# A change to a kernel

A Trainium2 kernel in raw Bass. Each change is traced through the code before it is run; then its result is given, and at the end why.

## The inputs

From the reference program:

~~~python
kernel_name = 'mk_audio_tower_d1_tok_audfeat256_r4_9af0e5'
~~~

The reference program's inputs, by name, type and shape:

~~~text
x: float32 [128, 125, 64]
L0_tok_w: float32 [5, 1, 64]
L0_tok_b: float32 [64]
L0_tok_gamma: float32 [64]
L0_tok_beta: float32 [64]
L0_tok_alpha: float32 [64]
L0_attn_A_log: float32 [16]
L0_attn_D_param: float32 [64]
L0_attn_scale: float32 [64]
L0_attn_W_dt: float32 [64, 64]
L0_attn_b_dt: float32 [64]
L0_attn_W_B: float32 [16, 64]
L0_attn_b_B: float32 [16]
L0_attn_W_C: float32 [16, 64]
L0_attn_b_C: float32 [16]
L0_ffn_Wr: float32 [64, 64]
L0_ffn_br: float32 [64]
L0_ffn_W1: float32 [64, 64, 128]
L0_ffn_b1: float32 [64, 128]
L0_ffn_W2: float32 [64, 128, 64]
L0_ffn_b2: float32 [64, 64]
~~~

## The kernel

This version passes the check below. Parts that the changes do not touch are left out, as marked.

~~~python
from contextlib import ExitStack
import concourse.bass as bass
from concourse import mybir
F32 = mybir.dt.float32
I32 = mybir.dt.int32
U32 = mybir.dt.uint32
ALU = mybir.AluOpType
ACT = mybir.ActivationFunctionType
ET = mybir.EngineType
AX_X = mybir.AxisListType.X
P = 128
T_IN = 125
C = 64
TAPS = 5
L = 63
GL = 7
NG = L // GL
CHUNKS = 3
GPC = NG // CHUNKS
CL = GL * GPC
SL = 16
NSL = -(-L // SL)
PL = 8
NPL = -(-L // PL)
PUT = 3
N = 16
S = L + 1
DC = 16
NDC = C // DC
U = DC * S
BANK = 512
E = 64
HID = 128
TOK = P * L
ROW = 68
TILES = L + E - 1
PAIRS = TILES // 2
UNIT = 4
UNITS = -(-PAIRS // UNIT)
UROWS = 2 * UNIT * P
CUTS = (0, 1, 4, NG)
EPS_GN = 0.001
EPS_LN = 1e-05
DT_MIN = 1e-19
DT_RESTART = 1e18
NPROJ = C + 2 * N
H_CR, HCP_CR, ADD_CR, G_CR, H2_CR = 4, 2, 2, 1, 1
RING = 4
WRING = 7
YRING = 4
WROW = HID + C + 1
OUT = 3 * C
CQ = -(-L // 8)
IDS = 32
def slab(n):
    return slice(SL * n, min(SL * (n + 1), L))
def unit_of(n):
    return (n // PAIRS) * UNITS + (n % PAIRS) // UNIT
def pool_upto(k):
    return k + 1 - dve_upto(k)
class Chain:
    def __init__(self, eng, sem, at=0):
        self.eng, self.sem, self.at = eng, sem, at
    def link(self, ins):
        ins.then_inc(self.sem, 1)
        self.at = self.at + 1
        self.eng.wait_ge(self.sem, self.at)
def build(nc, x, w, b, gamma, beta, alpha, A_log, D_param, scale, W_dt, b_dt, W_B, b_B, W_C, b_C,
          Wr, br, W1, b1, W2, b2, out):
    sorted_rows = [nc.dram_tensor(f"sorted_rows{k}", (UNITS * UROWS, C), F32, kind="Internal").ap() for k in range(2)]
    expert_out = [nc.dram_tensor(f"expert_out{k}", (UNITS * UROWS, C), F32, kind="Internal").ap() for k in range(2)]
    packed = nc.dram_tensor("packed", (E, P, WROW), F32, kind="Internal").ap()
    with ExitStack() as ctx:
        def sb(name, shape, dt=F32):
            return ctx.enter_context(nc.sbuf_tensor(name, shape, dt))
        def sem(name):
            return ctx.enter_context(nc.semaphore(name))
        XPAIRS = L + 2
        x_w1 = sb("x_w1", [P, XPAIRS * P])
        hg = sb("hg", [P, L, C])
        xp1 = sb("xp1", [P, L, ROW])
        dt_t = sb("dt_t", [P, C * S])
        xt = sb("xt", [P, XPAIRS * P])
        us_lg = sb("us_lg", [P, C * S])
        bc = sb("bc", [P, 2 * N, S])
        w_ring = sb("w_ring", [P, 4, U])
        hh_ring = sb("hh_ring", [P, 5, U])
        ident = sb("ident", [P, P])
# ... lines 89 to 120 left out
        te = sb("te", [1, 2 * P], I32)
# ... lines 122 to 131 left out
        xn = xn_flat[:, 0:(L + 1) * C].rearrange("p (l d) -> p l d", d=C)
        uP = x_w1[:, 0:PUT * PL // 2 * P].rearrange("p (k n) -> p k n", k=PUT)
        mask = [v.rearrange("p (c e l) -> p c e l", c=CHUNKS, l=CL)
                for v in (hh_flat[:, 0:E * L], xt[:, C * S:C * S + E * L])]
        w_flat = w_ring[:, :, :].rearrange("p k n -> p (k n)")
        tmp = w_flat
        tmp3 = tmp.rearrange("p (d s) -> p d s", s=S)
        dt3 = dt.rearrange("p (d s) -> p d s", s=S)
        rank = [v.rearrange("p (c e l) -> p c e l", c=CHUNKS, l=CL) for v in (w_flat[:, 0:E * L], xt[:, 0:E * L])]
        comb = [v.rearrange("p (l e) -> p l e", e=E) for v in (us_lg[:, 0:(L + 1) * E], hh_flat[:, 0:(L + 1) * E])]
        cT = w_flat[:, 0:2 * BANK].rearrange("p (k n) -> p k n", k=2)
        o = WRING * 2 * WROW
        w_in = x_w1[:, 0:o].rearrange("p (k t n) -> p k t n", k=WRING, n=WROW)
        rows_in = x_w1[:, o:o + RING * UNIT * P].rearrange("p (k q n) -> p k q n", k=RING, n=P)
        o += RING * UNIT * P
        xT_e = x_w1[:, o:o + 2 * P].rearrange("p (k n) -> p k n", k=2)
        o += 2 * P
        hT_e = x_w1[:, o:o + 4 * P].rearrange("p (k t n) -> p k t n", k=2, n=P)
        o += 4 * P
        y_e = x_w1[:, o:o + YRING * 2 * C].rearrange("p (k t d) -> p k t d", k=YRING, d=C)
        y1 = xt[:, 0:L * C].rearrange("p (l d) -> p l d", d=C)
        y2 = xt[:, L * C:2 * L * C].rearrange("p (l d) -> p l d", d=C)
        ps = ctx.enter_context(nc.psum_tensor("ps", [P, 8, BANK], F32))
        def banks(a, n):
            return ps[:, a:a + n, :].rearrange("p k n -> p (k n)")
        s_x = [sem(f"s_x{g}") for g in range(NG)]
        s_settled = sem("s_settled")
        s_xready = sem("s_xready")
        s_vecs = sem("s_vecs")
# ... lines 161 to 229 left out
        s_rows = [sem(f"s_rows{k}") for k in range(RING)]
        s_win = [sem(f"s_win{k}") for k in range(WRING)]
        s_rT = sem("s_rT")
        s_rTc = sem("s_rTc")
        s_hid = sem("s_hid")
        s_reluA = sem("s_reluA")
        s_reluB = sem("s_reluB")
        s_yps = sem("s_yps")
        s_yb = sem("s_yb")
        s_st = [sem(f"s_st{k}") for k in range(YRING)]
        s_yl = [[sem(f"s_yl{k}_{g}") for g in range(NG)] for k in range(2)]
        s_comb = sem("s_comb")
        s_cT = sem("s_cT")
        s_cTc = sem("s_cTc")
        s_cb = sem("s_cb")
        s_cbc = sem("s_cbc")
        s_b2 = sem("s_b2")
        s_fin = sem("s_fin")
        s_out = sem("s_out")
        def h_buf(k):
            return hh_ring[:, k % 2, :].rearrange("p (d s) -> p d s", s=S)
        def hc_buf(k):
            return hh_ring[:, 2 + k % 2, :].rearrange("p (d s) -> p d s", s=S)
        def settle(eng):
            eng.sem_inc(s_settled, 1)
        def experts(engine, g):
            return nc.values_load_multi_w_load_instructions(te[0:1, bass.ds(g, IDS)], engines=[engine],
                                                            min_val=0, max_val=E - 1, skip_runtime_bounds_check_because=
                                                            "te is a count of experts, clamped to E - 1")[1]
        block = ctx.enter_context(nc.Block())
        @block.sync
        def _(sp):
            flat = x.rearrange("b t c -> b (t c)")
            cut = [0] + [min((2 * GL * (g + 1) + 2), T_IN) for g in range(NG - 1)] + [T_IN]
            sp.dma_start(wcol[0:C, 0:1], w[4, 0, :].rearrange("(c a) -> c a", a=1)).then_inc(s_wcol, 16)
            for g in range(NG):
                a, z = cut[g] * C, cut[g + 1] * C
                sp.dma_start(x_w1[:, P + a:P + z], flat[:, a:z]).then_inc(s_x[g], 16)
            for v in range(2):
                half = slice(v * C, (v + 1) * C)
                sp.dma_start(wst[0:C, half], W_dt).then_inc(s_wproj, 16)
                sp.dma_start(wst[C:C + N, half], W_B).then_inc(s_wproj, 16)
                sp.dma_start(wst[C + N:NPROJ, half], W_C).then_inc(s_wproj, 16)
            for g in range(NG):
                sp.wait_ge(s_x[g], 16)
                sp.sem_inc(s_xready, 1)
            sp.wait_ge(s_pool, 5)
            for k in range(2):
                sp.dma_start(sorted_rows[k].rearrange("(p j t) r -> p j (t r)", p=P, t=2 * UNIT),
                             pad_rows[:, :].unsqueeze(1).broadcast_to([P, UNITS, 2 * UNIT * C])
                             ).then_inc(s_padw, 16)
            for k in range(2):
                sp.dma_start(expert_out[k].rearrange("(u p t) d -> u p t d", p=P, t=2 * UNIT)[UNITS - 1, :, TILES % (2 * UNIT):, :],
                             pad_rows[:, 0:(2 * UNIT - TILES % (2 * UNIT)) * C].rearrange("p (t d) -> p t d", d=C)
                             ).then_inc(s_padw, 16)
            sp.dma_start(wr[0:C, 0:E], Wr).then_inc(s_moew, 16)
            sp.dma_start(wr[C:C + 1, 0:E], br.rearrange("(a e) -> a e", a=1)).then_inc(s_moew, 16)
            for s in range(2):
                sp.dma_start(packed[:, s * C:(s + 1) * C, 0:HID], W1).then_inc(s_pack, 16)
            sp.dma_start(packed[:, :, HID:HID + C], W2).then_inc(s_pack, 16)
            sp.dma_start(packed[:, :, HID + C:WROW], b1.unsqueeze(2), allow_slow_non_contiguous=True).then_inc(s_pack, 16)
            sp.wait_ge(s_zero, 7)
            for t in range(2):
                sp.dma_start(b2w[t * C:(t + 1) * C, t * C:(t + 1) * C], b2).then_inc(s_b2, 16)
            def load_weights(h, q, es):
                n = h * PAIRS + q
                if n >= WRING:
                    sp.wait_ge(s_yb, n - WRING + 1)
                for t in range(2):
                    sp.dma_start(w_in[:, n % WRING, t, :], packed[bass.ds(es[t], 1), :, :].rearrange("a p n -> (a p) n")
                                 ).then_inc(s_win[n % WRING], 16)
            def load_rows(h, u):
                n = h * UNITS + u
                if n >= RING:
                    g, v = (n - RING) // UNITS, (n - RING) % UNITS
                    sp.wait_ge(s_rT, g * PAIRS + min(UNIT * (v + 1), PAIRS))
                sp.dma_start(rows_in[:, n % RING].rearrange("p q n -> p (q n)"),
                             sorted_rows[h][u * UROWS:(u + 1) * UROWS, :].rearrange("(p t) r -> p (t r)", t=2 * UNIT)
                             ).then_inc(s_rows[n % RING], 16)
            sp.wait_ge(s_pack, 16 * 4)
            sp.wait_ge(s_xT, NG)
            u = 0
            for n in range(2 * PAIRS):
                h, q = n // PAIRS, n % PAIRS
                ahead = min(n - WRING + 2 + 2 * UNIT, 2 * PAIRS - 1)
                while n >= WRING and u <= unit_of(ahead) and (u < UNITS or n >= PAIRS):
                    if u % UNITS == 0:
                        sp.wait_ge(s_disp[u // UNITS], 16 * L)
                    load_rows(u // UNITS, u % UNITS)
                    u = u + 1
                if q == 0:
                    sp.wait_ge(s_tei, h + 1)
                t = 2 * q % IDS
                if t == 0:
                    es = experts(ET.SP, h * P + 2 * q)
                load_weights(h, q, es[t:t + 2])
            for g in range(NG):
                sp.wait_ge(s_fin, g + 1)
                sp.dma_start(out[:, g * GL:(g + 1) * GL, :], hg[:, g * GL:(g + 1) * GL, :]
                             ).then_inc(s_out, 16)
            sp.wait_ge(s_out, 16 * NG)
        @block.gpsimd
        def _(pool):
            ch = Chain(pool, s_pool)
            ch.link(pool.memset(ident[:, :], 0.0))
            ch.link(pool.memset(ident2[:, :], 0.0))
            pool.affine_select(out=ident[:, :], in_=ident[:, :], compare_op=ALU.not_equal, fill=1.0, base=0,
                               pattern=[[-1, P]], channel_multiplier=1).then_inc(s_ident, 1)
            for s in range(2):
# ... lines 339 to 359 left out
            for n in range(NSL):
                m = slab(n)
                pool.wait_ge(s_ln, min(2 * n + 2, NPL))
                pool.tensor_tensor(us3[:, :, 1 + m.start:1 + m.stop], xn[:, m, :].rearrange("p l d -> p d l"),
                                   vecs[:, 5, :].unsqueeze(2).broadcast_to([P, C, m.stop - m.start]), ALU.mult
                                   ).then_inc(s_us, 1)
            up3 = up.rearrange("p (d s) -> p d s", s=S)
            def make_w(c, k):
                if k == 0:
                    pool.wait_ge(s_up, c + 1)
                pool.wait_ge(s_h, c * N + k + 1)
                settle(pool)
                pool.tensor_tensor(w_ring[:, k % 4, :].rearrange("p (d s) -> p d s", s=S),
                                   up3[:, bass.ds(c * DC, DC), :],
                                   bc[:, k:k + 1, :].broadcast_to([P, DC, S]), ALU.mult).then_inc(s_w, 1)
            def chunk(c, last):
                for k in range(N):
                    if k + 2 < N:
                        make_w(c, k + 2)
                    elif not last:
                        make_w(c + 1, k + 2 - N)
                    if not (last and k == N - 1):
                        pool.wait_ge(s_h, c * N + k + 1 + H_CR)
                        pool.wait_ge(s_add, c * (N + 1) + k + ADD_CR)
                        pool.tensor_tensor(hc_buf(k), h_buf(k),
                                           bc[:, N + k:N + k + 1, :].broadcast_to([P, DC, S]),
                                           ALU.mult).then_inc(s_hcp, 1)
            pool.wait_ge(s_bdiv, 1)
            make_w(0, 0)
# ... lines 389 to 391 left out
            with pool.Fori(0, NDC - 1) as c:
                chunk(c, False)
            chunk(NDC - 1, True)
            pool.wait_ge(s_padw, 64)
            for k in range(2):
                for l in range(L):
                    if l % GL == 0:
                        if k == 0:
                            pool.wait_ge(s_ln2, l // GL + 1)
                    if l % GL == 0 and l // GL in CUTS:
                        pool.wait_ge(s_slot, (len(CUTS) - 1) * k + 1 + CUTS.index(l // GL))
                    pool.indirect_dma_start(
                        out=sorted_rows[k], out_offset=bass.IndirectOffsetOnAxis(ap=slot_i[:, k, l:l + 1], axis=0),
                        in_=xp1[:, l, 0:C], in_offset=None).then_inc(s_disp[k], 16)
            for k, y in enumerate((y1, y2)):
                for j in range(YRING):
                    pool.wait_ge(s_st[j], 16 * (((k + 1) * PAIRS + YRING - 1 - j) // YRING))
                for l in range(L):
                    pool.indirect_dma_start(
                        out=y[:, l, :], out_offset=None, in_=expert_out[k],
                        in_offset=bass.IndirectOffsetOnAxis(ap=slot_i[:, k, l:l + 1], axis=0)
                    ).then_inc(s_yl[k][l // GL], 16)
        @block.tensor
        def _(pe):
            def x_transposes(g, k):
                pe.wait_ge(s_xready, g + 1)
                t = banks(2 * k, 2)
                for j in range(GL):
                    last = pe.transpose(t[:, j * P:(j + 1) * P],
                                        x_w1[:, (GL * g + 1 + j) * P:(GL * g + 2 + j) * P], ident[:, :])
                last.then_inc(s_xT, 1)
            def conv(g, k):
                o = ps[:, 6 + [0, 1, 0][k], :]
                for j in range(GL + 2):
                    lo, hi = max(j - 2, 0), min(j, GL - 1)
                    m = lo - (j - 2)
                    last = pe.matmul(o[:, lo * C:(hi + 1) * C], xt[:, (GL * g + j) * P:(GL * g + j + 1) * P],
                                     wconv[:, m:m + hi - lo + 1, :],
                                     start=(j == 0), stop=(j == GL + 1), skip_group_check=True)
                last.then_inc(s_conv, 1)
# ... lines 432 to 436 left out
            for g in range(NG):
                k = g % GPC
                if g < NG - 2:
                    if g > 0:
                        pe.wait_ge(s_xTc, g)
                    x_transposes(g + 2, (k + 2) % 3)
                pe.wait_ge(s_xTc, min(g + 2, NG))
                if g > 0:
                    pe.wait_ge(s_y, g)
                conv(g, k)
            pe.wait_ge(s_wproj, 16 * 6)
            pe.transpose(ps[:, 0, 0:NPROJ], wst[:, :], ident[0:NPROJ, 0:NPROJ]).then_inc(s_wT, 1)
            pe.wait_ge(s_wcat, 2)
            pe.wait_ge(s_zero, 6)
            pe.wait_ge(s_y, NG)
            def project(g):
                pe.wait_ge(s_uTc, g + 1)
                if g >= 2:
                    pe.wait_ge(s_projc, g - 1)
                for j in range(PL // 2):
                    a = NPROJ * 2 * (j % 2)
                    last = pe.matmul(ps[:, 4 + 2 * (g % 2) + j // 2, a:a + 2 * NPROJ], uP[:, g % PUT, j * P:(j + 1) * P],
                                     wcat[:, :], start=True, stop=True)
                last.then_inc(s_proj, 1)
# ... lines 461 to 497 left out
            def logits_of(g):
                pe.wait_ge(s_uTc, NPL + g + 1)
                if g >= 2:
                    pe.wait_ge(s_lgc, g - 1)
                t = banks(4 + 2 * (g % 2), 2)
                for j in range(GL):
                    last = pe.matmul(t[:, j * P:(j + 1) * P], uT[:, g % GPC, j * P:(j + 1) * P], wr[:, :],
                                     start=True, stop=True)
                last.then_inc(s_lg, 1)
            for g in range(NG):
# ... lines 508 to 511 left out
                for j in range(GL):
                    last = pe.transpose(t[0:C + 1, j * P:(j + 1) * P], xp1[:, g * GL + j, 0:C + 1], ident[:, :])
                last.then_inc(s_uT, 1)
                if g > 0:
                    logits_of(g - 1)
            logits_of(NG - 1)
            for k in range(2):
                pe.wait_ge(s_cnt, k + 1)
                pe.wait_ge(s_uTc, NPL + NG)
                pe.matmul(ps[:, 0, 0:E], ones[:, :], small[:, 0, :], start=True, stop=True).then_inc(s_tot, 1)
                pe.matmul(ps[:, 1, 0:E], tri[:, :], small[:, 0, :], start=True, stop=True).then_inc(s_tot, 1)
                pe.wait_ge(s_te, k + 1)
                pe.transpose(ps[0:1, 2, 0:P], tile_e[:, k:k + 1], ident[:, :]).then_inc(s_teT, 1)
            pe.wait_ge(s_tei, 2)
            def rows_T(n):
                u = unit_of(n)
                if n % PAIRS % UNIT == 0:
                    pe.wait_ge(s_rows[u % RING], 16 * (u // RING + 1))
                pe.transpose(ps[:, n % 2, 0:P], rows_in[:, u % RING, n % PAIRS % UNIT, :], ident[:, :]).then_inc(s_rT, 1)
            def hidden(n):
                pe.wait_ge(s_win[n % WRING], 32 * (n // WRING + 1))
                pe.wait_ge(s_rTc, n + 1)
                for t in range(2):
                    last = pe.matmul(ps[:, 2 + 2 * (n % 2) + t, 0:P], w_in[t * C:(t + 1) * C, n % WRING, t, 0:HID],
                                     xT_e[t * C:(t + 1) * C, n % 2, :], start=True, stop=True)
                last.then_inc(s_hid, 1)
            def outputs(n):
                pe.wait_ge(s_reluA, n + 1)
                pe.wait_ge(s_reluB, n + 1)
                if n >= 2:
                    pe.wait_ge(s_yb, n - 1)
                for t in range(2):
                    last = pe.matmul(ps[:, 6 + n % 2, t * OUT:(t + 1) * OUT], hT_e[:, n % 2, t, :],
                                     w_in[:, n % WRING, t, 0:OUT], start=True, stop=True)
                last.then_inc(s_yps, 1)
            rows_T(0)
            rows_T(1)
            hidden(0)
            for n in range(2 * PAIRS):
                if n + 2 < 2 * PAIRS:
                    rows_T(n + 2)
                if n + 1 < 2 * PAIRS:
                    hidden(n + 1)
                outputs(n)
            pe.wait_ge(s_b2, 32)
            pe.wait_ge(s_yb, 2 * PAIRS)
            def bias_of(q):
                pe.wait_ge(s_cTc, q + 1)
                if q >= 2:
                    pe.wait_ge(s_cbc, q - 1)
                for j in range(4):
                    last = pe.matmul(ps[:, 4 + q % 2, j * P:(j + 1) * P], cT[:, q % 2, j * P:(j + 1) * P], b2w[:, :],
                                     start=True, stop=True)
                last.then_inc(s_cb, 1)
            for q in range(CQ):
# ... lines 567 to 569 left out
                for j in range(4):
                    last = pe.transpose(ps[:, q % 2, j * P:(j + 1) * P],
                                        comb[0][:, 8 * q + 2 * j:8 * q + 2 * j + 2, :].rearrange("p l e -> p (l e)"), ident[:, :])
                last.then_inc(s_cT, 1)
                if q > 0:
# ... lines 575 to 577 left out
        def _(act):
# ... lines 579 to 590 left out
            with act.Fori(0, CHUNKS) as c:
                for k in range(GPC):
# ... lines 593 to 595 left out
                    act.activation(xt[:, bass.ds((GL * g + 1) * P, GL * P)], banks(2 * k, 2)[:, 0:GL * P],
                                   ACT.Copy).then_inc(s_xTc, 1)
            act.wait_ge(s_wT, 1)
            act.wait_ge(s_zero, 5)
            for v in range(2):
                half = slice(v * C, (v + 1) * C)
                act.activation(wcat[half, v * NPROJ:(v + 1) * NPROJ], ps[half, 0, 0:NPROJ], ACT.Copy).then_inc(s_wcat, 1)
            act.wait_ge(s_gnvar, 1)
            act.activation(gn[:, 2:3], gn[:, 1:2], ACT.Sqrt, bias=eps[:, 0:1]).then_inc(s_gnsd, 1)
            def deviation(n):
                act.wait_ge(s_var, n + 1)
                act.activation(lsm[:, 4, slab(n)], lsm[:, 3, slab(n)], ACT.Sqrt, scale=1.0 / C, bias=eps[:, 1:2]
                               ).then_inc(s_sd, 1)
            def normalise(g):
                act.wait_ge(s_nm, PL * g // SL + 1)
                for l in range(PL * g, min(PL * (g + 1), L)):
                    last = act.activation(xn[:, l, :], hg[:, l, :], ACT.Identity, scale=lsm[:, 5, l:l + 1],
                                          bias=lsm[:, 6, l:l + 1])
                last.then_inc(s_ln, 1)
            def uP_copy(g):
                act.wait_ge(s_uT, g + 1)
                if g >= PUT:
                    act.wait_ge(s_proj, g - PUT + 1)
                act.activation(uP[:, g % PUT, :], ps[:, g % 2, :], ACT.Copy).then_inc(s_uTc, 1)
            deviation(0)
            for g in range(NPL):
# ... lines 622 to 640 left out
            for t, d in parts:
                act.activation(t, t, ACT.Ln, bias=eps[:, 2:3]).then_inc(s_lnp, 1)
            for c, (t, d) in enumerate(parts):
                act.wait_ge(s_dt, c + 1)
# ... lines 645 to 648 left out
            def sum_out(c):
                act.wait_ge(s_add, (c + 1) * (N + 1) + ADD_CR)
                settle(act)
                act.activation(hg[:, :, bass.ds(c * DC, DC)].rearrange("p l d -> p d l"),
                               banks(0, 2).rearrange("p (d s) -> p d s", s=S)[:, :, 1:S], ACT.Copy
                               ).then_inc(s_h2, 1)
            def skip(c, j):
                d = c * DC + j
                act.activation(hh_ring[:, 4, j * S:(j + 1) * S], us3[:, d, :], ACT.Copy, scale=vecs[:, 4, d:d + 1]
                               ).then_inc(s_skip, 1)
# ... lines 659 to 685 left out
            def std(c):
                span = slice(CL * c, CL * (c + 1))
                act.wait_ge(s_stat, c + 1)
                act.activation(lsm[:, 4, span], lsm[:, 3, span], ACT.Sqrt, scale=1.0 / C, bias=eps[:, 1:2]
                               ).then_inc(s_std, 1)
            def norm(g):
                act.wait_ge(s_nmr, g // GPC + 1)
                for l in range(GL * g, GL * (g + 1)):
                    last = act.activation(xp1[:, l, 0:C], hg[:, l, :], ACT.Identity, scale=lsm[:, 5, l:l + 1],
                                          bias=lsm[:, 6, l:l + 1])
                last.then_inc(s_ln2, 1)
            def uT2_copy(g):
                act.wait_ge(s_uT, NPL + g + 1)
                if g >= GPC:
                    act.wait_ge(s_lg, g - GPC + 1)
                act.activation(uT[:, g % GPC, :], banks(2 * (g % 2), 2)[0:C + 1, 0:GL * P], ACT.Copy
                               ).then_inc(s_uTc, 1)
            def logits_copy(g):
                act.wait_ge(s_lg, g + 1)
                act.activation(logits[:, GL * g:GL * (g + 1), :],
                               banks(4 + 2 * (g % 2), 2)[:, 0:GL * P].rearrange("p (l n) -> p l n", n=P)[:, :, 0:E],
                               ACT.Copy
                               ).then_inc(s_lgc, 1)
            std(0)
# ... lines 710 to 712 left out
                    std(g // GPC + 1)
                if g + 1 < NG:
                    norm(g + 1)
                if g < NG:
                    uT2_copy(g)
                if g > 0:
                    logits_copy(g - 1)
            act.wait_ge(s_ediff, 1)
            act.activation(top[:, 1, :], top[:, 0, :], ACT.Exp).then_inc(s_eexp, 1)
            def xT_copy(n):
                act.wait_ge(s_rT, n + 1)
                act.activation(xT_e[:, n % 2, :], ps[:, n % 2, 0:P], ACT.Copy).then_inc(s_rTc, 1)
            def relu_A(n):
                act.wait_ge(s_hid, n + 1)
                if n >= 2:
                    act.wait_ge(s_yps, n - 1)
                act.activation(hT_e[:, n % 2, 0, :], ps[:, 2 + 2 * (n % 2), 0:P], ACT.Relu,
                               bias=w_in[:, n % WRING, 0, HID + C:WROW]).then_inc(s_reluA, 1)
            def store(n):
                h, q = n // PAIRS, n % PAIRS
                act.wait_ge(s_yb, n + 1)
                rows = expert_out[h].rearrange("(u p t) d -> u p t d", p=P, t=2 * UNIT)
                act.dma_start(rows[q // UNIT, :, 2 * (q % UNIT):2 * (q % UNIT) + 2, :],
                              y_e[:, n % YRING]).then_inc(s_st[n % YRING], 16)
            xT_copy(0)
            xT_copy(1)
            relu_A(0)
            for n in range(2 * PAIRS):
                if n + 2 < 2 * PAIRS:
                    xT_copy(n + 2)
                if n + 1 < 2 * PAIRS:
                    relu_A(n + 1)
                if n > 0:
                    store(n - 1)
            store(2 * PAIRS - 1)
            for q in range(CQ):
                act.wait_ge(s_cT, q + 1)
                if q >= 2:
                    act.wait_ge(s_cb, q - 1)
                act.activation(cT[:, q % 2, :], ps[:, q % 2, :], ACT.Copy).then_inc(s_cTc, 1)
        @block.vector
        def _(dve):
            ch = Chain(dve, s_dve)
            dve.memset(x_w1[:, 0:P], 0.0).then_inc(s_zero, 1)
            dve.memset(xt[:, 0:P], 0.0).then_inc(s_zero, 1)
            dve.memset(xt[:, (L + 1) * P:(L + 2) * P], 0.0).then_inc(s_zero, 1)
            dve.memset(x_w1[:, P + T_IN * C:(L + 2) * P], 0.0).then_inc(s_zero, 1)
            dve.memset(wcat[:, :], 0.0).then_inc(s_zero, 1)
            dve.memset(wr[:, E:P], 0.0).then_inc(s_zero, 1)
# ... lines 762 to 768 left out
            dve.memset(eps[:, 2:3], 1.0).then_inc(s_dve, 1)
            dve.memset(dt.rearrange("p (d s) -> p d s", s=S)[:, :, 0:1], DT_RESTART).then_inc(s_dve, 1)
            dve.memset(bc[:, :, 0:1], 0.0).then_inc(s_dve, 1)
            ch.at = 6
            ch.link(dve.memset(xn[:, L, :], 0.0))
# ... lines 774 to 795 left out
            neg_v, alpha_1 = ps[:, 2:3, 0:C], ps[:, 2:3, C:2 * C]
            dve.tensor_scalar(ps[:, 2, C:2 * C], vecs[:, 3, :], -1.0, None, ALU.add).then_inc(s_dve, 1)
            ch.at = ch.at + 1
            ch.link(dve.tensor_tensor(gn[:, 4:5], gn[:, 0:1], gn[:, 3:4], ALU.mult))
# ... lines 800 to 802 left out
            def group_norm(n):
                m, w = slab(n), slab(n).stop - slab(n).start
                h, t = hg[:, m, :], gtmp[:, n % 2, 0:w, :]
                ch.link(dve.scalar_tensor_tensor(out=h, in0=h_gamma[:, m, :], scalar=gn[:, 3:4],
                                                 in1=neg_v.broadcast_to([P, w, C]), op0=ALU.mult, op1=ALU.subtract))
                if n >= 2:
                    dve.wait_ge(s_hn, n - 1)
                dve.scalar_tensor_tensor(out=t, in0=h, scalar=0.0, in1=alpha_1.broadcast_to([P, w, C]),
                                         op0=ALU.min, op1=ALU.mult).then_inc(s_neg, 1)
            def statistics(n):
                m = slab(n)
# ... lines 814 to 826 left out
            def factors(n):
                m = slab(n)
                dve.wait_ge(s_sd, n + 1)
                ch.link(dve.reciprocal(lsm[:, 5, m], lsm[:, 4, m]))
                dve.scalar_tensor_tensor(out=lsm[:, 6, m], in0=lsm[:, 0, m], scalar=-0.5, in1=lsm[:, 5, m],
                                         op0=ALU.mult, op1=ALU.mult).then_inc(s_nm, 1)
            def projected(g):
                dve.wait_ge(s_proj, g + 1)
                t = ps[:, 4 + 2 * (g % 2):6 + 2 * (g % 2), 0:4 * NPROJ].rearrange("p k (m n) -> p n k m", n=NPROJ)
                cuts = ((0, 2, 4),) if g + 1 < NPL else ((0, 1, 4), (1, 2, 3))
                for i, (k0, k1, w) in enumerate(cuts):
# ... lines 838 to 840 left out
                    dve.tensor_tensor(dt3[:, :, span].rearrange("p n (k m) -> p n k m", m=w), t[:, 0:C, k0:k1, 0:w],
                                      bias[:, 0:C], ALU.add).then_inc(s_dve, 1)
                    ch.at = ch.at + 1
                    last = dve.tensor_tensor(bc[:, :, span].rearrange("p n (k m) -> p n k m", m=w), t[:, C:NPROJ, k0:k1, 0:w],
# ... lines 845 to 849 left out
            def magnitudes(n):
                m = slab(n)
                dve.wait_ge(s_dve, ch.at)
                cols = slice(1 + m.start, 1 + m.stop)
                dve.tensor_scalar(tmp3[:, :, cols].bitcast(U32), dt3[:, :, cols].bitcast(U32), 1, 1,
                                  ALU.logical_shift_left, ALU.logical_shift_right).then_inc(s_abs, 1)
# ... lines 856 to 874 left out
            dve.wait_ge(s_acols, 1)
            dve.tensor_scalar(a_exp[:, 1, :], a_exp[:, 0, :], -1.0, None, ALU.mult).then_inc(s_acols, 1)
            dve.tensor_scalar(a_exp[:, 2, :], a_exp[:, 0, :], -0.5, None, ALU.mult).then_inc(s_acols, 1)
            dve.reciprocal(a_exp[:, 3, :], a_exp[:, 0, :]).then_inc(s_acols, 1)
            dve.wait_ge(s_acols, 4)
            dve.tensor_tensor(bc[:, 0:N, :], bc[:, 0:N, :], a_exp[:, 3, :].unsqueeze(2).broadcast_to([P, N, S]),
                              ALU.mult).then_inc(s_bdiv, 1)
            dve.wait_ge(s_us, NSL)
            ch.link(dve.memset(xp1[:, :, C:C + 1], 1.0))
            parts = [[v[:, c * U:(c + 1) * U] for v in (tmp, dt, up, us_lg)] for c in range(NDC)]
            for c, (t, d, v, u) in enumerate(parts):
                dve.wait_ge(s_lnp, c + 1)
                ch.link(dve.scalar_tensor_tensor(out=d, in0=d, scalar=0.0, in1=t, op0=ALU.max, op1=ALU.add))
                dve.tensor_scalar(d, d, DT_MIN, None, ALU.max).then_inc(s_dt, 1)
            dve.wait_ge(s_dt, NDC)
            for c, (t, d, v, u) in enumerate(parts):
# ... lines 891 to 893 left out
                ch.link(dve.scalar_tensor_tensor(out=r, in0=t, scalar=-2.0, in1=r, op0=ALU.add, op1=ALU.mult))
                dve.tensor_tensor(v, r, u, ALU.mult).then_inc(s_up, 1)
            def times_tanh(i, k):
                wv = w_ring[:, k % 4, :]
                dve.wait_ge(s_w, i + 1)
                dve.wait_ge(s_th, i + 1)
                dve.tensor_tensor(wv, banks(6, 2), wv, ALU.mult).then_inc(s_g, 1)
            def times_c(c, k):
                dve.wait_ge(s_h, c * N + k + 1 + H_CR)
                dve.wait_ge(s_add, c * (N + 1) + k + ADD_CR)
                dve.tensor_tensor(hc_buf(k), h_buf(k), bc[:, N + k:N + k + 1, :].broadcast_to([P, DC, S]),
                                  ALU.mult).then_inc(s_hcv, 1)
            def ssm_chunk(c, last):
                for k in range(N):
# ... lines 908 to 942 left out
            def scales_of(c):
                span = slice(CL * c, CL * (c + 1))
                dve.wait_ge(s_std, c + 1)
                ch.link(dve.reciprocal(lsm[:, 5, span], lsm[:, 4, span]))
                dve.scalar_tensor_tensor(out=lsm[:, 6, span], in0=lsm[:, 0, span], scalar=-0.5, in1=lsm[:, 5, span],
                                         op0=ALU.mult, op1=ALU.mult).then_inc(s_nmr, 1)
            stats_of(0)
            for c in range(CHUNKS):
# ... lines 951 to 956 left out
            def rank_of(k, c):
                span = slice(CL * c, CL * (c + 1))
                ch.link(dve.tensor_copy(top[:, 2 + k, span], mi[:, span, k]))
                m = mask[k][:, c]
                flat = m.rearrange("p e l -> p (e l)")
                iota, other = (iota_e[:, :], flat) if k == 0 else (iota_p, zero_p.broadcast_to([P, E * CL]))
                ch.link(dve.tensor_tensor(m, iota.unsqueeze(2).broadcast_to([P, E, CL]),
                                          top[:, 2 + k:3 + k, span].broadcast_to([P, E, CL]), ALU.is_equal))
                ch.link(dve.tensor_tensor_scan(rank[k][:, c].rearrange("p e l -> p (e l)"), flat, other, 0.0,
                                               ALU.add, ALU.max if k == 0 else ALU.add))
            def choose(c):
                for g in range(GPC * c, GPC * (c + 1)):
                    dve.wait_ge(s_lgc, g + 1)
                    for l in range(GL * g, GL * (g + 1)):
                        dve.max(mx[:, l, :], logits[:, l, :]).then_inc(s_dve, 1)
                    ch.at = ch.at + GL
                    dve.wait_ge(s_dve, ch.at)
                    for l in range(GL * g, GL * (g + 1)):
                        dve.max_index(mi[:, l, :], mx[:, l, :], logits[:, l, :]).then_inc(s_dve, 1)
                    ch.at = ch.at + GL
                dve.wait_ge(s_dve, ch.at)
                rank_of(0, c)
# ... lines 979 to 996 left out
            def place(k):
# ... lines 998 to 1019 left out
                for g in range(NG):
# ... lines 1021 to 1024 left out
                    ch.link(dve.tensor_tensor(r, base_p[:, c].unsqueeze(2).broadcast_to([P, E, GL]),
                                              rank[k][:, c, :, a:a + GL], ALU.add))
                    ch.link(dve.tensor_tensor(m, r, m, ALU.mult))
                    ch.link(dve.tensor_reduce(top[:, 6, span], m.rearrange("p e l -> p l e"), AX_X, ALU.add))
                    if g + 1 in CUTS[1:]:
                        rows_of(k, GL * CUTS[CUTS.index(g + 1) - 1], GL * (g + 1))
                ch.link(dve.tensor_scalar(under, ends, tile_no[:, 0:1], None, ALU.is_le))
                dve.tensor_reduce(tile_e[:, k:k + 1], under, AX_X, ALU.add).then_inc(s_te, 1)
                dve.wait_ge(s_teT, k + 1)
                dve.tensor_scalar(te[:, k * P:(k + 1) * P], ps[0:1, 2, 0:P], float(E - 1), None, ALU.min
                                  ).then_inc(s_tei, 1)
                dve.wait_ge(s_slot, (len(CUTS) - 1) * (k + 1))
            for c in range(CHUNKS):
                choose(c)
            ch.link(dve.tensor_copy(iota_p, iota_e[:, :]))
            ch.link(dve.memset(zero_p, 0.0))
            place(0)
            dve.tensor_tensor(top[:, 0, :], mx[:, :, 1], mx[:, :, 0], ALU.subtract).then_inc(s_ediff, 1)
            for c in range(CHUNKS):
                rank_of(1, c)
            place(1)
            dve.wait_ge(s_eexp, 1)
            ch.link(dve.tensor_scalar(top[:, 4, :], top[:, 1, :], 1.0, None, ALU.add))
            ch.link(dve.reciprocal(top[:, 5, :], top[:, 4, :]))
            ch.link(dve.tensor_tensor(gate2[:, :], top[:, 1, :], top[:, 5, :], ALU.mult))
            def relu_B(n):
                dve.wait_ge(s_hid, n + 1)
                dve.tensor_scalar(hT_e[:, n % 2, 1, :], ps[:, 3 + 2 * (n % 2), 0:P],
                                  w_in[:, n % WRING, 1, HID + C:WROW], 0.0, ALU.add, ALU.max
                                  ).then_inc(s_reluB, 1)
            def y_copy(n):
                k = n % YRING
                if n >= YRING:
                    dve.wait_ge(s_st[k], 16 * (n // YRING))
                dve.wait_ge(s_yps, n + 1)
                dve.tensor_copy(y_e[:, k], ps[:, 6 + n % 2, 0:2 * OUT].rearrange("p (t d) -> p t d", d=OUT)[:, :, OUT - C:OUT]
                                ).then_inc(s_yb, 1)
            relu_B(0)
            for n in range(2 * PAIRS):
                if n + 1 < 2 * PAIRS:
                    relu_B(n + 1)
                y_copy(n)
            gates = (top[:, 5, :], gate2[:, :])
            for k in range(2):
                dve.memset(comb[k][:, L, :], 0.0).then_inc(s_dve, 1)
                ch.at = ch.at + 1
                for l in range(L):
                    last = dve.tensor_scalar(comb[k][:, l, :], iota_e[:, :], top[:, 2 + k, l:l + 1], gates[k][:, l:l + 1],
                                             ALU.is_equal, ALU.mult)
                    last.then_inc(s_dve, 1)
                ch.at = ch.at + L
# ... lines 1076 to 1080 left out
            def gate_rows(k, g):
                span = slice(GL * g, GL * (g + 1))
                y = (y1, y2)[k]
                dve.wait_ge(s_yl[k][g], 16 * GL)
                ch.link(dve.tensor_tensor(y[:, span, :], y[:, span, :],
                                          gates[k][:, span].unsqueeze(2).broadcast_to([P, GL, C]), ALU.mult))
                return dve.tensor_tensor(hg[:, span, :], hg[:, span, :], y[:, span, :], ALU.add)
# ... lines 1088 to 1097 left out
_INS = ["x", "L0_tok_w", "L0_tok_b", "L0_tok_gamma", "L0_tok_beta", "L0_tok_alpha", "L0_attn_A_log",
# ... lines 1099 to 1101 left out
def kernel(**inputs):
# ... lines 1103 to 1108 left out
    for name in _INS:
        a = _np.ascontiguousarray(inputs[name])
        arrays[f"in_{name}"] = a
        args.append(nc.dram_tensor(f"in_{name}", a.shape, _mybir.dt.from_np(a.dtype), kind="ExternalInput").ap())
    args.append(nc.dram_tensor("out_dram", (P, L, C), F32, kind="ExternalOutput").ap())
# ... lines 1114 to 1117 left out
~~~

## The check

Each version is built for the chip and then run in the instruction-level simulator with its race detector on. The run must end, and the outputs must be finite and agree with the reference within bounds. A version can fail by a data race, a semaphore race, a deadlock, NaN or inf, wrong values, a read of memory that it has not written, or a refusal by the build. The simulator fills memory that was never written with NaN and refuses most reads of bytes that still belong to an earlier tile. The race detector takes semaphore waits and drains, with what follows from them, as order. Queue order serves between TensorE's matmuls and transposes, except in the row-tile case below; on another engine it does not order a compute instruction's write after an earlier compute instruction's read, whatever the distance. It also counts as data races, when nothing orders them, two engines on one PSUM bank and 32-partition quadrant, reads included; two matmuls from different row tiles of one tiling mode into one bank and quadrant; and two Pool instructions in which different Q7 cores both read or both write the same 16 partitions, the cores being counted from each operand's start partition. A wait on an engine's compute instruction covers its earlier compute instructions. Most reads of SBUF or PSUM bytes last written under another tensor's name are refused, padding included.

## Change 1, to the kernel above

~~~diff
--- before.py
+++ after.py
@@ -4,6 +4,7 @@
 F32 = mybir.dt.float32
 I32 = mybir.dt.int32
 U32 = mybir.dt.uint32
+U8 = mybir.dt.uint8
 ALU = mybir.AluOpType
 ACT = mybir.ActivationFunctionType
 ET = mybir.EngineType
@@ -46,14 +47,22 @@
 NPROJ = C + 2 * N
 H_CR, HCP_CR, ADD_CR, G_CR, H2_CR = 4, 2, 2, 1, 1
 RING = 4
-WRING = 7
+XRING = 8
+WRING = XRING + 15
 YRING = 4
+STEPS = -(-PAIRS // 2)
 WROW = HID + C + 1
+BLOCK = 4 * P * WROW
 OUT = 3 * C
 CQ = -(-L // 8)
 IDS = 32
 def slab(n):
     return slice(SL * n, min(SL * (n + 1), L))
+def pairs_of(i):
+    h, d = divmod(i, STEPS)
+    return range(h * PAIRS + 2 * d, h * PAIRS + min(2 * d + 2, PAIRS))
+def step_of(n):
+    return n // PAIRS * STEPS + n % PAIRS // 2
 def unit_of(n):
     return (n // PAIRS) * UNITS + (n % PAIRS) // UNIT
 def pool_upto(k):
@@ -140,15 +149,17 @@
         rank = [v.rearrange("p (c e l) -> p c e l", c=CHUNKS, l=CL) for v in (w_flat[:, 0:E * L], xt[:, 0:E * L])]
         comb = [v.rearrange("p (l e) -> p l e", e=E) for v in (us_lg[:, 0:(L + 1) * E], hh_flat[:, 0:(L + 1) * E])]
         cT = w_flat[:, 0:2 * BANK].rearrange("p (k n) -> p k n", k=2)
-        o = WRING * 2 * WROW
-        w_in = x_w1[:, 0:o].rearrange("p (k t n) -> p k t n", k=WRING, n=WROW)
+        o = XRING * 2 * WROW
+        w_places = [v[:, 2 * WROW * k:2 * WROW * (k + 1)].rearrange("p (t n) -> p t n", t=2)
+                    for v, count in ((x_w1, XRING), (dt_t, 10), (bc[:, :, :].rearrange("p n s -> p (n s)"), 5))
+                    for k in range(count)]
         rows_in = x_w1[:, o:o + RING * UNIT * P].rearrange("p (k q n) -> p k q n", k=RING, n=P)
         o += RING * UNIT * P
-        xT_e = x_w1[:, o:o + 2 * P].rearrange("p (k n) -> p k n", k=2)
-        o += 2 * P
-        hT_e = x_w1[:, o:o + 4 * P].rearrange("p (k t n) -> p k t n", k=2, n=P)
+        xT_e = x_w1[:, o:o + 4 * P].rearrange("p (k q n) -> p k q n", k=2, n=P)
         o += 4 * P
-        y_e = x_w1[:, o:o + YRING * 2 * C].rearrange("p (k t d) -> p k t d", k=YRING, d=C)
+        hT_e = x_w1[:, o:o + 8 * P].rearrange("p (k t q n) -> p k t q n", k=2, t=2, n=P)
+        o += 8 * P
+        y_e = x_w1[:, o:o + YRING * 4 * C].rearrange("p (k q t d) -> p k q t d", k=YRING, q=2, d=C)
         y1 = xt[:, 0:L * C].rearrange("p (l d) -> p l d", d=C)
         y2 = xt[:, L * C:2 * L * C].rearrange("p (l d) -> p l d", d=C)
         ps = ctx.enter_context(nc.psum_tensor("ps", [P, 8, BANK], F32))
@@ -250,12 +261,15 @@
             return hh_ring[:, k % 2, :].rearrange("p (d s) -> p d s", s=S)
         def hc_buf(k):
             return hh_ring[:, 2 + k % 2, :].rearrange("p (d s) -> p d s", s=S)
+        def w_of(n):
+            return w_places[n % WRING]
         def settle(eng):
             eng.sem_inc(s_settled, 1)
         def experts(engine, g):
             return nc.values_load_multi_w_load_instructions(te[0:1, bass.ds(g, IDS)], engines=[engine],
-                                                            min_val=0, max_val=E - 1, skip_runtime_bounds_check_because=
-                                                            "te is a count of experts, clamped to E - 1")[1]
+                                                            min_val=0, max_val=(E - 1) * BLOCK,
+                                                            skip_runtime_bounds_check_because="te is a count of experts, "
+                                                            "clamped to E - 1, times the bytes of a block")[1]
         block = ctx.enter_context(nc.Block())
         @block.sync
         def _(sp):
@@ -291,18 +305,20 @@
             sp.wait_ge(s_zero, 7)
             for t in range(2):
                 sp.dma_start(b2w[t * C:(t + 1) * C, t * C:(t + 1) * C], b2).then_inc(s_b2, 16)
+            blocks = packed.rearrange("e p n -> (e p n)").bitcast(U8)
             def load_weights(h, q, es):
                 n = h * PAIRS + q
                 if n >= WRING:
-                    sp.wait_ge(s_yb, n - WRING + 1)
+                    sp.wait_ge(s_yb, step_of(n - WRING) + 1)
                 for t in range(2):
-                    sp.dma_start(w_in[:, n % WRING, t, :], packed[bass.ds(es[t], 1), :, :].rearrange("a p n -> (a p) n")
+                    sp.dma_start(w_of(n)[:, t, :].bitcast(U8),
+                                 blocks[bass.ds(es[t], BLOCK)].rearrange("(p n) -> p n", p=P)
                                  ).then_inc(s_win[n % WRING], 16)
             def load_rows(h, u):
                 n = h * UNITS + u
                 if n >= RING:
                     g, v = (n - RING) // UNITS, (n - RING) % UNITS
-                    sp.wait_ge(s_rT, g * PAIRS + min(UNIT * (v + 1), PAIRS))
+                    sp.wait_ge(s_rT, g * STEPS + UNIT // 2 * (v + 1))
                 sp.dma_start(rows_in[:, n % RING].rearrange("p q n -> p (q n)"),
                              sorted_rows[h][u * UROWS:(u + 1) * UROWS, :].rearrange("(p t) r -> p (t r)", t=2 * UNIT)
                              ).then_inc(s_rows[n % RING], 16)
@@ -323,6 +339,9 @@
                 if t == 0:
                     es = experts(ET.SP, h * P + 2 * q)
                 load_weights(h, q, es[t:t + 2])
+            while u < 2 * UNITS:
+                load_rows(u // UNITS, u % UNITS)
+                u = u + 1
             for g in range(NG):
                 sp.wait_ge(s_fin, g + 1)
                 sp.dma_start(out[:, g * GL:(g + 1) * GL, :], hg[:, g * GL:(g + 1) * GL, :]
@@ -405,7 +424,7 @@
                         in_=xp1[:, l, 0:C], in_offset=None).then_inc(s_disp[k], 16)
             for k, y in enumerate((y1, y2)):
                 for j in range(YRING):
-                    pool.wait_ge(s_st[j], 16 * (((k + 1) * PAIRS + YRING - 1 - j) // YRING))
+                    pool.wait_ge(s_st[j], 16 * (((k + 1) * STEPS + YRING - 1 - j) // YRING))
                 for l in range(L):
                     pool.indirect_dma_start(
                         out=y[:, l, :], out_offset=None, in_=expert_out[k],
@@ -523,38 +542,45 @@
                 pe.wait_ge(s_te, k + 1)
                 pe.transpose(ps[0:1, 2, 0:P], tile_e[:, k:k + 1], ident[:, :]).then_inc(s_teT, 1)
             pe.wait_ge(s_tei, 2)
-            def rows_T(n):
-                u = unit_of(n)
-                if n % PAIRS % UNIT == 0:
-                    pe.wait_ge(s_rows[u % RING], 16 * (u // RING + 1))
-                pe.transpose(ps[:, n % 2, 0:P], rows_in[:, u % RING, n % PAIRS % UNIT, :], ident[:, :]).then_inc(s_rT, 1)
-            def hidden(n):
-                pe.wait_ge(s_win[n % WRING], 32 * (n // WRING + 1))
-                pe.wait_ge(s_rTc, n + 1)
-                for t in range(2):
-                    last = pe.matmul(ps[:, 2 + 2 * (n % 2) + t, 0:P], w_in[t * C:(t + 1) * C, n % WRING, t, 0:HID],
-                                     xT_e[t * C:(t + 1) * C, n % 2, :], start=True, stop=True)
+            def rows_T(i):
+                for j, n in enumerate(pairs_of(i)):
+                    u = unit_of(n)
+                    if n % PAIRS % UNIT == 0:
+                        pe.wait_ge(s_rows[u % RING], 16 * (u // RING + 1))
+                    last = pe.transpose(ps[:, i % 2, j * P:(j + 1) * P], rows_in[:, u % RING, n % PAIRS % UNIT, :],
+                                        ident[:, :])
+                last.then_inc(s_rT, 1)
+            def hidden(i):
+                for n in pairs_of(i):
+                    pe.wait_ge(s_win[n % WRING], 32 * (n // WRING + 1))
+                pe.wait_ge(s_rTc, i + 1)
+                for j, n in enumerate(pairs_of(i)):
+                    for t in range(2):
+                        last = pe.matmul(ps[:, 2 + 2 * (i % 2) + t, j * P:(j + 1) * P],
+                                         w_of(n)[t * C:(t + 1) * C, t, 0:HID],
+                                         xT_e[t * C:(t + 1) * C, i % 2, j, :], start=True, stop=True)
                 last.then_inc(s_hid, 1)
-            def outputs(n):
-                pe.wait_ge(s_reluA, n + 1)
-                pe.wait_ge(s_reluB, n + 1)
-                if n >= 2:
-                    pe.wait_ge(s_yb, n - 1)
-                for t in range(2):
-                    last = pe.matmul(ps[:, 6 + n % 2, t * OUT:(t + 1) * OUT], hT_e[:, n % 2, t, :],
-                                     w_in[:, n % WRING, t, 0:OUT], start=True, stop=True)
+            def outputs(i):
+                pe.wait_ge(s_reluA, i + 1)
+                pe.wait_ge(s_reluB, i + 1)
+                if i >= 1:
+                    pe.wait_ge(s_yb, i)
+                for j, n in enumerate(pairs_of(i)):
+                    for t in range(2):
+                        last = pe.matmul(ps[:, 6 + j, t * OUT:(t + 1) * OUT], hT_e[:, i % 2, t, j, :],
+                                         w_of(n)[:, t, 0:OUT], start=True, stop=True)
                 last.then_inc(s_yps, 1)
             rows_T(0)
             rows_T(1)
             hidden(0)
-            for n in range(2 * PAIRS):
-                if n + 2 < 2 * PAIRS:
-                    rows_T(n + 2)
-                if n + 1 < 2 * PAIRS:
-                    hidden(n + 1)
-                outputs(n)
+            for i in range(2 * STEPS):
+                if i + 2 < 2 * STEPS:
+                    rows_T(i + 2)
+                if i + 1 < 2 * STEPS:
+                    hidden(i + 1)
+                outputs(i)
             pe.wait_ge(s_b2, 32)
-            pe.wait_ge(s_yb, 2 * PAIRS)
+            pe.wait_ge(s_yb, 2 * STEPS)
             def bias_of(q):
                 pe.wait_ge(s_cTc, q + 1)
                 if q >= 2:
@@ -719,32 +745,36 @@
                     logits_copy(g - 1)
             act.wait_ge(s_ediff, 1)
             act.activation(top[:, 1, :], top[:, 0, :], ACT.Exp).then_inc(s_eexp, 1)
-            def xT_copy(n):
-                act.wait_ge(s_rT, n + 1)
-                act.activation(xT_e[:, n % 2, :], ps[:, n % 2, 0:P], ACT.Copy).then_inc(s_rTc, 1)
-            def relu_A(n):
-                act.wait_ge(s_hid, n + 1)
-                if n >= 2:
-                    act.wait_ge(s_yps, n - 1)
-                act.activation(hT_e[:, n % 2, 0, :], ps[:, 2 + 2 * (n % 2), 0:P], ACT.Relu,
-                               bias=w_in[:, n % WRING, 0, HID + C:WROW]).then_inc(s_reluA, 1)
-            def store(n):
-                h, q = n // PAIRS, n % PAIRS
-                act.wait_ge(s_yb, n + 1)
-                rows = expert_out[h].rearrange("(u p t) d -> u p t d", p=P, t=2 * UNIT)
-                act.dma_start(rows[q // UNIT, :, 2 * (q % UNIT):2 * (q % UNIT) + 2, :],
-                              y_e[:, n % YRING]).then_inc(s_st[n % YRING], 16)
+            def xT_copy(i):
+                m = len(pairs_of(i))
+                act.wait_ge(s_rT, i + 1)
+                act.activation(xT_e[:, i % 2, 0:m, :].rearrange("p q n -> p (q n)"), ps[:, i % 2, 0:m * P], ACT.Copy
+                               ).then_inc(s_rTc, 1)
+            def relu_A(i):
+                act.wait_ge(s_hid, i + 1)
+                if i >= 2:
+                    act.wait_ge(s_yps, i - 1)
+                for j, n in enumerate(pairs_of(i)):
+                    last = act.activation(hT_e[:, i % 2, 0, j, :], ps[:, 2 + 2 * (i % 2), j * P:(j + 1) * P], ACT.Relu,
+                                          bias=w_of(n)[:, 0, HID + C:WROW])
+                last.then_inc(s_reluA, 1)
+            def store(i):
+                q, m = pairs_of(i)[0] % PAIRS, len(pairs_of(i))
+                act.wait_ge(s_yb, i + 1)
+                rows = expert_out[i // STEPS].rearrange("(u p t) d -> u p t d", p=P, t=2 * UNIT)
+                act.dma_start(rows[q // UNIT, :, 2 * (q % UNIT):2 * (q % UNIT) + 2 * m, :],
+                              y_e[:, i % YRING, 0:m].rearrange("p q t d -> p (q t) d")).then_inc(s_st[i % YRING], 16)
             xT_copy(0)
             xT_copy(1)
             relu_A(0)
-            for n in range(2 * PAIRS):
-                if n + 2 < 2 * PAIRS:
-                    xT_copy(n + 2)
-                if n + 1 < 2 * PAIRS:
-                    relu_A(n + 1)
-                if n > 0:
-                    store(n - 1)
-            store(2 * PAIRS - 1)
+            for i in range(2 * STEPS):
+                if i + 2 < 2 * STEPS:
+                    xT_copy(i + 2)
+                if i + 1 < 2 * STEPS:
+                    relu_A(i + 1)
+                if i > 0:
+                    store(i - 1)
+            store(2 * STEPS - 1)
             for q in range(CQ):
                 act.wait_ge(s_cT, q + 1)
                 if q >= 2:
@@ -1031,7 +1061,7 @@
                 ch.link(dve.tensor_scalar(under, ends, tile_no[:, 0:1], None, ALU.is_le))
                 dve.tensor_reduce(tile_e[:, k:k + 1], under, AX_X, ALU.add).then_inc(s_te, 1)
                 dve.wait_ge(s_teT, k + 1)
-                dve.tensor_scalar(te[:, k * P:(k + 1) * P], ps[0:1, 2, 0:P], float(E - 1), None, ALU.min
+                dve.tensor_scalar(te[:, k * P:(k + 1) * P], ps[0:1, 2, 0:P], float(E - 1), float(BLOCK), ALU.min, ALU.mult
                                   ).then_inc(s_tei, 1)
                 dve.wait_ge(s_slot, (len(CUTS) - 1) * (k + 1))
             for c in range(CHUNKS):
@@ -1047,23 +1077,25 @@
             ch.link(dve.tensor_scalar(top[:, 4, :], top[:, 1, :], 1.0, None, ALU.add))
             ch.link(dve.reciprocal(top[:, 5, :], top[:, 4, :]))
             ch.link(dve.tensor_tensor(gate2[:, :], top[:, 1, :], top[:, 5, :], ALU.mult))
-            def relu_B(n):
-                dve.wait_ge(s_hid, n + 1)
-                dve.tensor_scalar(hT_e[:, n % 2, 1, :], ps[:, 3 + 2 * (n % 2), 0:P],
-                                  w_in[:, n % WRING, 1, HID + C:WROW], 0.0, ALU.add, ALU.max
-                                  ).then_inc(s_reluB, 1)
-            def y_copy(n):
-                k = n % YRING
-                if n >= YRING:
-                    dve.wait_ge(s_st[k], 16 * (n // YRING))
-                dve.wait_ge(s_yps, n + 1)
-                dve.tensor_copy(y_e[:, k], ps[:, 6 + n % 2, 0:2 * OUT].rearrange("p (t d) -> p t d", d=OUT)[:, :, OUT - C:OUT]
+            def relu_B(i):
+                dve.wait_ge(s_hid, i + 1)
+                for j, n in enumerate(pairs_of(i)):
+                    last = dve.tensor_scalar(hT_e[:, i % 2, 1, j, :], ps[:, 3 + 2 * (i % 2), j * P:(j + 1) * P],
+                                             w_of(n)[:, 1, HID + C:WROW], 0.0, ALU.add, ALU.max)
+                last.then_inc(s_reluB, 1)
+            def y_copy(i):
+                m = len(pairs_of(i))
+                if i >= YRING:
+                    dve.wait_ge(s_st[i % YRING], 16 * (i // YRING))
+                dve.wait_ge(s_yps, i + 1)
+                dve.tensor_copy(y_e[:, i % YRING, 0:m],
+                                ps[:, 6:6 + m, 0:2 * OUT].rearrange("p q (t d) -> p q t d", d=OUT)[:, :, :, OUT - C:OUT]
                                 ).then_inc(s_yb, 1)
             relu_B(0)
-            for n in range(2 * PAIRS):
-                if n + 1 < 2 * PAIRS:
-                    relu_B(n + 1)
-                y_copy(n)
+            for i in range(2 * STEPS):
+                if i + 1 < 2 * STEPS:
+                    relu_B(i + 1)
+                y_copy(i)
             gates = (top[:, 5, :], gate2[:, :])
             for k in range(2):
                 dve.memset(comb[k][:, L, :], 0.0).then_inc(s_dve, 1)
~~~

### Trace

1. The diff, in order.
- Constants: `U8`, `XRING = 8`, `WRING = 23`, `STEPS = 32` (PAIRS is 63), `BLOCK = 4*128*193 = 98816`; helpers `pairs_of`, `step_of`.
- Views: `w_places` over `x_w1` (8), `dt_t` (10), `bc` (5); `xT_e`, `hT_e`, `y_e` doubled in `x_w1`.
- `experts`: maximum 63*BLOCK. SP: byte view `blocks`, waits on `s_yb` and `s_rT` in steps, trailing `load_rows` loop.
- Pool: `s_st` counts by STEPS.
- PE: two pairs per step; `rows_T` in bank i%2, `hidden` in 2..5, `outputs` in 6+j.
- ACT and DVE: copies, relus, stores per step; `te` times BLOCK.

2. Space. `x_w1` has 65*128 = 8320 columns. Weights take 8*386 = 3088, rows reach 5136, `xT_e` 5648, `hT_e` 6672, `y_e` 7696. In `dt_t`, 3860 of 4096; in `bc`, 1930 of 2048. No tensor grows. `s_win` adds 16 semaphores; the printed ones plus roughly one for each of 69 hidden lines give about 150, against the 256 on the core, of which some are reserved.

3. Weight addresses. `te` is min(count, 63) * 98816, at most 6,225,408, below 2^24, so the fp32 datapath gives an exact I32. `blocks` holds 64*98816 = 6,324,224 bytes and the last slice ends exactly there. Source is [128, 772] bytes; destination `w_of(n)[:, t, :].bitcast(U8)` is 193*4 = 772 per partition. Both sides are U8, so there is no cast on the SP queue. `te` reads reach 224+32 = 256, its size.

4. Can a load into `dt_t` or `bc` hit an SSM reader? The first load follows `sp.wait_ge(s_tei, h + 1)`. DVE raises `s_tei` after `dve.wait_ge(s_lgc, g + 1)` for all g, so ACT's earlier dt reads are covered. Pool's reads of `bc` in `make_w` are followed by DVE's `s_w` waits. The consumer of `s_hcp` is in left-out lines; the `s_hcp` count is taken by the state sums that feed `sum_out`, as the names suggest, but those lines are not printed. DVE's own `times_c` precedes `s_tei` on its queue, and the semaphore covers it.

5. Does anything touch `dt_t` or `bc` later? The printed late views are `us_lg`, `hh_flat`, `xt`, `w_flat`, `xp1`, `hg`; none is in those two. Views in lines 89 to 131 are left out, as are parts of place. This remains an unseen risk, not a finding. All printed readers of the slots (`hidden`, relus, `outputs`) follow the DMA through `s_win`, directly or through `s_hid`.

6. Slot reuse. n = 23 rewrites slot 0 after `s_yb` >= step_of(0)+1 = 1. `y_copy(0)` waited for `s_yps`; PE's `outputs(0)` waited for `s_reluA` and `s_reluB`, so both bias reads and both matmuls are finished. n = 86 gives n-23 = 63, step 32, wait 33: pair 63 is indeed in step 32. n = 125 waits step_of(102)+1 = 32+19+1 = 52. `s_win` waits 32*(n//23+1), and the next increment comes only after the previous count was consumed.

7. Does SP starve PE of rows? At n = 23, `ahead` = 10, so units 0 to 2 are loaded before the wait for `s_yb` 1. `outputs(0)` follows `rows_T(2)`, pairs 4 and 5, unit 1: present. At n = 83 the wait is 31; `outputs(30)` follows `rows_T(32)`, pair 63, unit 16; `ahead` = 70 has loaded unit 17. At n = 125 `ahead` = 112, unit 28. Units 29 to 31 come from the new trailing loop. No wait on yb stands among them.

8. Row ring waits. Unit 28 waits g=1, v=8: `s_rT` >= 50, steps to 49, pairs 34 and 35 of half 1, the last of unit 24. PE reaches `rows_T(49)` after `outputs(46)`, needing weights to pair 94, all issued. Unit 31 waits 56, step 55, unit 27: loaded. v=15 in half 0 waits 32, and pair 62 is step 31. No cycle.

9. PSUM banks 0 and 1. `rows_T(i+2)` rewrites bank i%2; `hidden(i)` earlier waited `s_rTc` >= i+1, which is `xT_copy(i)`. `xT_copy(i+2)` rewrites `xT_e[i%2]` after `s_rT` i+3, whose transposes come after `hidden(i)` on PE.

10. Banks 2 to 5. Row tile t goes to bank 2+2*(i%2)+t, so the two row tiles never share a bank. j=0 and j=1 share a bank but only one row tile; the second start clears bits, and neither group accumulates afterwards. `hidden(i+1)` comes after `outputs(i-1)`, which waited for relu i-1, the last readers of those banks. Columns end at 256.

11. Banks 6 and 7. Both are used in every step of two pairs, and the wait became `if i >= 1: pe.wait_ge(s_yb, i)`, which is `y_copy(i-1)`. Is it circular? `y_copy(i-1)` needs only `outputs(i-1)`, the store of step i-5, and the preceding `relu_B(i)`, whose `hidden(i)` is issued in iteration i-1 before `outputs(i-1)`. It closes without a cycle.

12. `hT_e`. `relu_A(i)` waits `s_yps` >= i-1, `outputs(i-2)`. `relu_B(i+1)` has no such wait, but `y_copy(i-1)` earlier on DVE waited `s_yps` >= i, `outputs(i-1)`, the last reader of that half. Indices agree: `i % 2, t, j`.

13. `y_copy` reads [P, m, 2, 64] over m banks and writes `y_e[:, i % YRING, 0:m]` of that shape; `projected` already uses partition plus three free dims on DVE. One PSUM input, SBUF output: legal. Reuse of `y_e` waits 16*(i//4) on the slot's own semaphore, which is the store of i-4.

14. Stores. q is even, so q%4 is 0 or 2 and rows 0:4 or 4:8 stay in one unit; `y_e` merges (q t) contiguously. The last, q=62, m=1, writes 4:6 of unit 15, and SP's padding fills 6:8. Pool waits 16*((32(k+1)+3-j)//4), 128 and then 256: eight stores per slot per half. Store 32 cannot precede the eighth completion, since `y_copy(32)` waits 128.

15. ACT order: iteration i does `xT_copy(i+2)`, `relu_A(i+1)`, `store(i-1)`. PE's `hidden(i+1)` needs `xT_copy(i+1)` from iteration i-1, held by `s_yb` i-2 before it. The final `pe.wait_ge(s_yb, 2 * STEPS)` matches 64 increments and frees banks 0, 1, 4 and 5.

16. Weighing. No printed line fails. The riskiest new access is the early weight load into `dt_t` and `bc`, closed by `sp.wait_ge(s_tei, h + 1)` as far as printed lines reach; the remaining doubt is a hidden alias of those tensors or of the `x_w1` tail, and the byte view at the builder. A pass is expected.

Verdict before the run: it passes the check (chance of passing: 84 in 100).

### Result

The version passed the check. It also gave the right result on a Trainium2 chip.

## Why change 1 passed

A near version deadlocked:

~~~text
DeadlockException: Deadlock detected!
simulate(): machine quiescent with 12 timeline(s) still parked — deadlock:
  The program has branches, so an instruction said to be still to come may never run.
  Core 0: PE is stuck at I-3739 (Matmult, kernel.py:547): s_rows1 (Sem183) is 112 and must be >= 128. Everything found on this core that adds to it has run; SP I-986 (DMACopy, kernel.py:322) is the last in program order.
  Core 0: PL is stuck at I-2005 (EventSemaphore, just before kernel.py:426): s_st0 (Sem216) is 224 and must be >= 256. ACT I-5208 (DMACopy, kernel.py:762) would add 16, but comes 9 instructions after I-5194, where ACT is stuck; 1 more instruction would add to it.
[cut]
~~~

From that version to this one:

~~~diff
--- before.py
+++ after.py
@@ -340,4 +340,7 @@
                     es = experts(ET.SP, h * P + 2 * q)
                 load_weights(h, q, es[t:t + 2])
+            while u < 2 * UNITS:
+                load_rows(u // UNITS, u % UNITS)
+                u = u + 1
             for g in range(NG):
                 sp.wait_ge(s_fin, g + 1)
~~~

The riskiest spot is the supply of row units at the end of SP's loop. `load_rows` runs inside it only while `u <= unit_of(ahead)`, with `ahead = min(n - WRING + 2 + 2 * UNIT, 2 * PAIRS - 1)`. In the kernel before the change `WRING` is 7, so `ahead` is n + 3 and the last trips reach 125, unit 31. Now `WRING` is 23 and `ahead` is n - 13. At the last n, 125, it is 112, so the loop ends with unit 28 loaded.

The added `while u < 2 * UNITS:` issues units 29, 30 and 31. Their ring waits on `s_rT` are met by PE work that needs only loaded units: the last asks for 56 steps, which end in unit 27.

The near version lacks only that loop. PE then waits in `rows_T(58)`, which begins unit 29, for `16 * (u // RING + 1)` = 128 on `s_rows1`, and holds 112 from seven loads. The message agrees: 112 against 128, with every increment found already run. Pool's wait is a consequence: `s_st0` is 224, fourteen stores, and the two left, steps 56 and 60, lie behind ACT's stalled copies. The rule comes from the code: loads issued must equal loads awaited.

The trace in hindsight. The forecast was right. Step 7 decided it: it computed `ahead` = 112 and unit 28 at n = 125, and gave units 29 to 31 to the trailing loop. Step 8 showed that their waits form no cycle. Step 4 rested on a guess for `s_hcp` ("as the names suggest"), step 5 on unseen views, and step 2 on an estimate of the hidden semaphores. The pass settles these for this program: no race on `dt_t` or `bc` was reported, the build took the byte view, and the semaphores sufficed. Step 16 ranked the weight places as riskiest, while the near version shows that the tail of the row loads was one three-line loop from a deadlock.

To carry over. When a ring depth also sets how far another stream is prefetched, compute the last index that the prefetch reaches at the final trip, and check that every unit the consumer awaits is issued, inside the loop or after it.
